# A change to a kernel

A Trainium2 kernel in raw Bass. Each change is traced through the code before it is run; then its result is given, and at the end why.

## The inputs

From the reference program:

~~~python
kernel_name = 'mk_gnn_resnorm_d4_gnn_r8_9f9839'
~~~

The reference program's inputs, by name, type and shape:

~~~text
x: float32 [12500, 128]
src: int32 [200000]
dst: int32 [200000]
edge_attr_128: float32 [200000, 128]
edge_type_16: int32 [200000]
edge_weight: float32 [200000]
L0_gnn_W1: float32 [128, 128]
L0_gnn_W2: float32 [128, 128]
L0_gnn_w_ih: float32 [384, 256]
L0_gnn_w_hh: float32 [384, 128]
L0_gnn_b_ih: float32 [384]
L0_gnn_b_hh: float32 [384]
L1_gnn_relation_weights: float32 [16, 128, 128]
L1_gnn_self_weight: float32 [128, 128]
L1_gnn_bias: float32 [128]
L2_gnn_W_msg: float32 [256, 128]
L2_gnn_b_msg: float32 [128]
L2_gnn_W_upd: float32 [256, 128]
L2_gnn_b_upd: float32 [128]
L2_gnn_gamma: float32 [128]
L2_gnn_beta: float32 [128]
L3_gnn_Wl1: float32 [128, 128]
L3_gnn_Wr1: float32 [128, 128]
L3_gnn_b1: float32 [128]
L3_gnn_Wl2: float32 [128, 128]
L3_gnn_Wr2: float32 [128, 128]
L3_gnn_b2: float32 [128]
~~~

## The kernel

This version passes the check below. Parts that the changes do not touch are left out, as marked.

~~~python
from contextlib import ExitStack
import numpy as np
import concourse.bass as bass
from concourse import mybir
F32 = mybir.dt.float32
I32 = mybir.dt.int32
ALU = mybir.AluOpType
ACT = mybir.ActivationFunctionType
AX = mybir.AxisListType
ds = bass.ds
class Memory:
    pass
# ... lines 13 to 16 left out
        self.credits, self.sp, self.sp_end, self.dve, self.act, self.pe = credits, sp, sp_end, dve, act, pe
P = 128
N = 12500
E = 200000
D = 128
R = 16
NT = -(-N // P)
NPAD = NT * P
NC = -(-E // P)
SLOTS = 16
QUAD = 4
NQ = SLOTS // QUAD
GROUPS = -(-(NC + NT - 1) // SLOTS)
ITEMS = GROUPS * SLOTS
JC = ITEMS // P
W1 = D + 1
NTAB = 8
# ... lines 34 to 38 left out
C_ID, C_IOTA, C_LOW, C_K, C_TRASH, C_BOUND = 0, P, 2 * P, 3 * P, 3 * P + JC, 3 * P + JC + 1
C_TAB = C_BOUND + 1
# ... lines 41 to 51 left out
def column(ap, n):
    return ap.to_broadcast([P, n])
def plan_phase(nc, m, d):
    with ExitStack() as ctx:
        def sb(name, shape, dt=F32):
            return ctx.enter_context(nc.sbuf_tensor(name, shape, dt))
        def ps(name):
            return ctx.enter_context(nc.psum_tensor(name, [P, 512], F32))
        def sem(name):
            return ctx.enter_context(nc.semaphore(name))
# ... lines 62 to 82 left out
        incl = sb("incl", [P, NT])
        first = sb("first", [P, NT])
# ... lines 85 to 90 left out
        chunk = sb("chunk", [P, JC])
# ... lines 92 to 96 left out
        rows = sb("rows", [P, 4, JC, P])
# ... lines 98 to 103 left out
        chain, act_chain = sem("plan_chain"), sem("act_chain")
        row_idx, row_in, start_ps, start_sb = sem("row_idx"), sem("row_in"), sem("start_ps"), sem("start_sb")
        chunk_ready, rows_in, rows_ready, rows_tp, rows_done = (sem("chunk_ready"), sem("rows_in"), sem("rows_ready"),
                                                                 sem("rows_tp"), sem("rows_done"))
# ... lines 108 to 113 stand in the diff
        def _(sp):
            sp.dma_start(firsts_i[:], d["first_dst"].partition_broadcast(P)).then_inc(load_firsts, 16)
            sp.dma_start(consts[:], d["consts"]).then_inc(load_const, 16)
# ... lines 117 to 119 left out
            sp.dma_start(m.x[:, :, 0:D], d["x_pad"].rearrange("(t p) f -> p t f", p=P)).then_inc(load_x, 16)
# ... lines 121 to 132 left out
            sp.dma_start(m.item_tc[:], d["tc_dram"].rearrange("(a b) p -> a (b p)", a=1)).then_inc(tc_row, 16)
            sp.wait_ge(tc_row, 16)
            sp.wait_ge(load_x, 16 * (1 + len(loads)))
        @block.gpsimd
# ... lines 137 to 142 stand in the diff
            pool.indirect_dma_start(out=drow_i[:], out_offset=None, in_=d["dst_rows"],
                                    in_offset=bass.IndirectOffsetOnAxis(ap=lastrow_i[:], axis=0)).then_inc(row_in, 16)
            pool.wait_ge(chunk_ready, 1)
            for j in range(JC):
                pool.indirect_dma_start(out=rows_i[:, j, :], out_offset=None, in_=d["edge_rows"],
                                        in_offset=bass.IndirectOffsetOnAxis(ap=chunk_i[:, j:j + 1], axis=0)).then_inc(rows_in, 16)
                pool.indirect_dma_start(out=rows_w[:, j, :], out_offset=None, in_=d["weight_rows"],
                                        in_offset=bass.IndirectOffsetOnAxis(ap=chunk_i[:, j:j + 1], axis=0)).then_inc(rows_in, 16)
        @block.vector
        def _(dve):
            n = [0]
            def link(ins):
                n[0] += 1
                ins.then_inc(chain, 1)
                dve.wait_ge(chain, n[0])
# ... lines 158 to 175 left out
            link(v.tensor_scalar_add(hi_f[:], start[:, 1:NT + 1], float(P - 1)))
            link(v.tensor_copy(hi_i[:], hi_f[:]))
            link(v.tensor_scalar(hi_s[:], hi_i[:], 7, None, op0=ALU.arith_shift_right))
            link(v.tensor_copy(hi[:], hi_s[:]))
            link(v.tensor_tensor(some[:], start[:, 1:NT + 1], start[:, 0:NT], ALU.is_gt))
            link(v.tensor_tensor(cnt[:], hi[:], lo[:], ALU.subtract))
            link(v.tensor_tensor(cnt[:], cnt[:], some[:], ALU.mult))
# ... lines 183 to 188 stand in the diff
            for j in range(JC):
                link(v.tensor_scalar(mask[:, 0, :], first[:], k[:, j:j + 1], None, op0=ALU.is_le, op1=ALU.add,
                                     accum_out=ntile[:, j:j + 1]))
                link(v.scalar_tensor_tensor(mask[:, 1, :], first[:], k[:, j:j + 1], dg[:], ALU.is_le, ALU.mult,
                                            accum_out=goff[:, j:j + 1]))
            link(v.tensor_scalar(valid[:], k, incl[:, NT - 1:NT], None, op0=ALU.is_lt))
# ... lines 195 to 198 left out
            v.tensor_copy(chunk_i[:], chunk[:]).then_inc(chunk_ready, 1)
# ... lines 200 to 214 left out
        def _(pe):
            ident = consts[:, C_ID:C_ID + P]
# ... lines 217 to 226 left out
            for j in range(JC):
                if j:
                    pe.wait_ge(rows_done, j)
                for a in range(4):
                    last = nc.tensor.transpose(pc[:, a * P:(a + 1) * P], rows[:, a, j, :], ident)
                last.then_inc(rows_tp, 1)
        @block.scalar
        def _(act):
            act.wait_ge(fold_ps, 2)
            nc.scalar.activation(m.fold[:, 0, :], pc[:, 0:3 * D], ACT.Copy)
            nc.scalar.activation(m.fold[:, 1, :], pd[:, 0:3 * D], ACT.Copy).then_inc(fold_sb, 1)
            with act.Fori(0, JC) as j:
                act.wait_ge(rows_tp, j + 1)
# ... lines 240 to 245 stand in the diff
            return ctx.enter_context(nc.sbuf_tensor(name, shape, dt))
        def ps(name, n):
            return ctx.enter_context(nc.psum_tensor(name, [P, n, 512], F32))
        def sem(name):
            return ctx.enter_context(nc.semaphore(name))
        src_row, ps_m, ps_z = ps("ps_src", 2), ps("ps_m", 2), ps("ps_z", 4)
        ohw = sb("ohw", [P, 2, QUAD, P])
        same = sb("same", [P, 2, QUAD, P])
        tmp = sb("tmp", [P, QUAD, P])
        dup = sb("dup", [P, QUAD])
        away = sb("away", [P, QUAD])
        m_sb = sb("m_sb", [P, 2, QUAD, P])
# ... lines 258 to 272 stand in the diff
            zp = m.zeros[:].unsqueeze(1).to_broadcast([P, rows, W1])
            for k in range(NTAB):
                sp.dma_start(d["tables"][k * TROWS:(k + 1) * TROWS, :].rearrange("(p r) f -> p r f", p=P), zp).then_inc(tables_zero, 16)
            sp.sem_inc(m_ready, 2)
            sp.sem_inc(z_ready, 2)
            sp.sem_inc(freed, NQ)
            with sp.Fori(0, GROUPS) as j:
                for q in range(NQ):
                    sp.wait_ge(landed[q], (j + 1) * (QUAD * 16))
                    sp.nop(nofuse=True)
# ... lines 283 to 289 stand in the diff
                    pool.wait_ge(freed, j * NQ + q + NQ - 1)
                    pool.wait_ge(idx_ready, j * NQ + q + 1)
                    pool.wait_ge(z_ready, j * NQ + q + 1 + 2)
                    pool.nop(nofuse=True)
                    for i in range(QUAD):
                        s = q * QUAD + i
                        pool.indirect_dma_start(
                            out=d["tables"], out_offset=bass.IndirectOffsetOnAxis(ap=ix[:, s:s + 1], axis=0),
                            in_=z_sb[:, s, :], in_offset=None, compute_op=ALU.add).then_inc(landed[q], 16)
            for q in range(NQ):
                pool.wait_ge(landed[q], GROUPS * QUAD * 16)
# ... lines 301 to 350 stand in the diff
                    last.then_inc(m_ps, 1)
# ... lines 352 to 360 stand in the diff
            with act.Fori(0, GROUPS) as j:
                for q in range(NQ):
                    b = q % 2
                    t = j * NQ + q
                    act.wait_ge(m_ps, t + 1)
                    nc.scalar.activation(m_sb[:, b].rearrange("p i e -> p (i e)"), ps_m[:, b, :], ACT.Copy).then_inc(m_ready, 1)
                    act.wait_ge(z_ps, t + 1)
# ... lines 368 to 484 stand in the diff
    def link(self, ins):
        self.n += 1
        ins.then_inc(self.sem, 1)
        self.eng.wait_ge(self.sem, self.base + self.n)
    def end(self):
# ... lines 490 to 522 stand in the diff
    c.eng.nop(nofuse=True)
    v.bn_aggr(mv, stats).then_inc(var_ready, 1)
    c.eng.wait_ge(sd_ready, count)
    c.link(v.reciprocal(rs, sd))
    return v.tensor_scalar(out, y, mv[:, 0:1], rs, op0=ALU.subtract, op1=ALU.mult)
def gru_tile(nc, m, d, s):
    v, te, ac = nc.vector, nc.tensor, nc.scalar
    b4, b5, b6, b7 = s.bank
# ... lines 531 to 536 left out
    xs, xT, tout = s.sb("xs", [P, D]), s.sb("xT", [P, P]), s.sb("tout", [P, R * D])
# ... lines 538 to 540 left out
    var_ready, sd_ready, x_ready, xT_ps, xT_ready = (s.sem("var_ready"), s.sem("sd_ready"), s.sem("x_ready"),
                                                     s.sem("xT_ps"), s.sem("xT_ready"))
    prod, ev_act, ev_dve, written = s.sem("prod"), s.sem("ev_act"), s.sem("ev_dve"), s.sem("written")
    ident = m.consts[:, C_ID:C_ID + P]
# ... lines 545 to 550 left out
    def sp(sp, t):
        sp.wait_ge(tab_used, t + 1)
        sp.nop(nofuse=True)
        sp.dma_start(tb[:], d["tables"].rearrange("(k n) f -> n k f", k=NTAB)[ds(t * P, P), :, :]).then_inc(tab_in, 16)
        sp.wait_ge(ev_act, (t + 2) * 2)
        sp.nop(nofuse=True)
        sp.wait_ge(ev_dve, (t + 2) * 3)
        sp.nop(nofuse=True)
        sp.dma_start(d["rel_table"].rearrange("(n r) o -> n (r o)", r=R)[ds(t * P, P), :], tout[:]).then_inc(written, 16)
    def sp_end(sp):
        sp.wait_ge(written, 16 * (NT + 1))
    def dve(dve, t):
        c = Chain(dve, s.chain, t, s.steps)
        x, acc = tile_of(m.x, t), tile_of(m.acc, t)
# ... lines 565 to 611 left out
    def pe(pe, t):
# ... lines 613 to 629 left out
        te.matmul(b6[:, D:2 * D], xt, m.whh[:, 2 * D:3 * D], start=False, stop=True).then_inc(gates, 1)
        pe.wait_ge(x_ready, t + 1)
        te.transpose(b4[:, 0:P], xs[:], ident).then_inc(xT_ps, 1)
        pe.wait_ge(xT_ready, t + 1)
        te.matmul(b6[:, 2 * D:3 * D], ident_ones, m.b1[:], start=True, stop=False)
        te.matmul(b6[:, 2 * D:3 * D], xT[:], m.selfw[:], start=False, stop=True).then_inc(prod, 1)
        for i, bank in enumerate((b5, b7, b4, b5)):
            if i == 3:
                pe.wait_ge(ev_act, t * 2 + 3)
            te.matmul(bank[:], xT[:], m.rel[:, i * 512:(i + 1) * 512], start=True, stop=True).then_inc(prod, 1)
# ... lines 640 to 646 stand in the diff
    var_ready, sd_ready, x_ready, xT_ps, xT_ready = (s.sem("var_ready"), s.sem("sd_ready"), s.sem("x_ready"),
                                                     s.sem("xT_ps"), s.sem("xT_ready"))
    prod, out_ready, written = s.sem("prod"), s.sem("out_ready"), s.sem("written")
    ident = m.consts[:, C_ID:C_ID + P]
    def credits(sp):
        sp.sem_inc(written, 16)
    def sp(sp, t):
        sp.wait_ge(out_ready, t + 1)
        sp.nop(nofuse=True)
        sp.dma_start(d["msg_table"][ds(t * P, P), :], out[:]).then_inc(written, 16)
    def sp_end(sp):
        sp.wait_ge(written, 16 * (NT + 1))
    def dve(dve, t):
        c = Chain(dve, s.chain, t, s.steps)
        x, acc = tile_of(m.x, t), tile_of(m.acc, t)
        c.link(v.tensor_scalar_max(deg[:], m.acc[:, ds(t, 1), D:W1].rearrange("p a f -> p (a f)"), 1.0))
        c.link(v.reciprocal(deg[:], deg[:]))
        v.tensor_scalar_mul(m.inv_deg[:, ds(t, 1)], deg[:], 1.0)
        c.link(v.scalar_tensor_tensor(y[:], acc, 0.0, x, ALU.max, ALU.add))
        c.link(v.tensor_scalar_mul(tile_of(m.acc, t, W1), m.zeros[:], 1.0))
        norm(nc, c, y[:], stats[:], mv[:], var_ready, sd[:], sd_ready, t + 1, rs[:], xs[:]).then_inc(x_ready, 1)
        dve.wait_ge(x_ready, t + 1)
        v.tensor_scalar_mul(x, xs[:], 1.0)
        c.end()
    def act(act, t):
        act.wait_ge(var_ready, t + 1)
        ac.activation(sd[:], mv[:, 1:2], ACT.Sqrt, bias=m.eps[:]).then_inc(sd_ready, 1)
        act.wait_ge(xT_ps, t + 1)
        ac.activation(xT[:], b4[:, 0:P], ACT.Copy).then_inc(xT_ready, 1)
        act.wait_ge(prod, t + 1)
        act.wait_ge(written, (t + 1) * 16)
        ac.activation(out[:], b5[:, 0:D], ACT.Copy).then_inc(out_ready, 1)
    def pe(pe, t):
        pe.wait_ge(x_ready, t + 1)
        te.transpose(b4[:, 0:P], xs[:], ident).then_inc(xT_ps, 1)
        pe.wait_ge(xT_ready, t + 1)
        te.matmul(b5[:, 0:D], m.ones[0:1, 0:P], m.b_msg[:], start=True, stop=False)
        te.matmul(b5[:, 0:D], xT[:], m.wmsg[:, 0, :], start=False, stop=True).then_inc(prod, 1)
# ... lines 685 to 691 stand in the diff
    var_ready, sd_ready, x_ready, mean_ready, mxT_ps, mxT_ready = (
        s.sem("var_ready"), s.sem("sd_ready"), s.sem("x_ready"), s.sem("mean_ready"), s.sem("mxT_ps"), s.sem("mxT_ready"))
    prod, written = s.sem("prod"), s.sem("written")
    ident = m.consts[:, C_ID:C_ID + P]
# ... lines 696 to 704 stand in the diff
        c = Chain(dve, s.chain, t, s.steps)
        x, acc = tile_of(m.x, t), tile_of(m.acc, t)
        v.tensor_scalar_mul(mx[:, D:2 * D], x, 1.0).then_inc(mean_ready, 1)
        v.tensor_scalar(mx[:, 0:D], acc, m.inv_deg[:, ds(t, 1)], None, op0=ALU.mult).then_inc(mean_ready, 1)
        dve.wait_ge(mean_ready, (t + 1) * 2)
        c.link(v.tensor_scalar_mul(tile_of(m.acc, t, W1), m.zeros[:], 1.0))
# ... lines 711 to 716 left out
        dve.wait_ge(written, (t + 1) * 16)
        norm(nc, c, y[:], stats[:], mv[:], var_ready, sd[:], sd_ready, t * 2 + 2, rs[:], xs[:]).then_inc(x_ready, 1)
        dve.wait_ge(x_ready, t + 1)
        v.tensor_scalar_mul(x, xs[:], 1.0)
        c.end()
    def act(act, t):
        act.wait_ge(mxT_ps, t + 1)
        ac.activation(mxT[:], b4[:, 0:2 * P], ACT.Copy).then_inc(mxT_ready, 1)
# ... lines 725 to 730 stand in the diff
        te.transpose(b4[:, P:2 * P], mx[:, D:2 * D], ident).then_inc(mxT_ps, 1)
        pe.wait_ge(mxT_ready, t + 1)
        te.matmul(b5[:, 0:D], m.ones[0:1, 0:P], m.b_upd[:], start=True, stop=False)
        te.matmul(b5[:, 0:D], mxT[:, P:2 * P], m.wupd[:, 0, :], start=False, stop=False)
        te.matmul(b5[:, 0:D], mxT[:, 0:P], m.wupd[:, 1, :], start=False, stop=True).then_inc(prod, 1)
    return TileProgram(credits=credits, sp=sp, sp_end=sp_end, dve=dve, act=act, pe=pe)
def sage1_tile(nc, m, d, s):
    v, te, ac = nc.vector, nc.tensor, nc.scalar
    b4, b5, b6, b7 = s.bank
    mx, mxT, h, hT = s.sb("mx", [P, 2 * D]), s.sb("mxT", [P, 2 * P]), s.sb("h", [P, D]), s.sb("hT", [P, P])
    mean_ready, mxT_ps, mxT_ready, prod, h_ready, hT_ps, hT_ready, own, x_ready, written = (
        s.sem("mean_ready"), s.sem("mxT_ps"), s.sem("mxT_ready"), s.sem("prod"), s.sem("h_ready"), s.sem("hT_ps"),
        s.sem("hT_ready"), s.sem("own"), s.sem("x_ready"), s.sem("written"))
    ident = m.consts[:, C_ID:C_ID + P]
    def credits(sp):
        sp.sem_inc(written, 16)
    def sp(sp, t):
        sp.wait_ge(h_ready, t + 1)
        sp.nop(nofuse=True)
        sp.dma_start(d["h_table"][ds(t * P, P), :], h[:]).then_inc(written, 16)
    def sp_end(sp):
        sp.wait_ge(written, 16 * (NT + 1))
    def dve(dve, t):
        c = Chain(dve, s.chain, t, s.steps)
        x, acc = tile_of(m.x, t), tile_of(m.acc, t)
        v.tensor_scalar_mul(mx[:, D:2 * D], x, 1.0).then_inc(mean_ready, 1)
        v.tensor_scalar(mx[:, 0:D], acc, m.inv_deg[:, ds(t, 1)], None, op0=ALU.mult).then_inc(mean_ready, 1)
        dve.wait_ge(mean_ready, (t + 1) * 2)
        c.link(v.tensor_scalar_mul(tile_of(m.acc, t, W1), m.zeros[:], 1.0))
        dve.wait_ge(own, t + 1)
        v.tensor_tensor(x, x, b7[:, 0:D], ALU.add).then_inc(x_ready, 1)
        c.end()
    def act(act, t):
        act.wait_ge(mxT_ps, t + 1)
        ac.activation(mxT[:], b4[:, 0:2 * P], ACT.Copy).then_inc(mxT_ready, 1)
        act.wait_ge(prod, t + 1)
        act.wait_ge(written, (t + 1) * 16)
        ac.activation(h[:], b5[:, 0:D], ACT.Relu).then_inc(h_ready, 1)
        act.wait_ge(hT_ps, t + 1)
        ac.activation(hT[:], b6[:, 0:P], ACT.Copy).then_inc(hT_ready, 1)
    def pe(pe, t):
        pe.wait_ge(mean_ready, (t + 1) * 2)
        te.transpose(b4[:, 0:P], mx[:, 0:D], ident)
        te.transpose(b4[:, P:2 * P], mx[:, D:2 * D], ident).then_inc(mxT_ps, 1)
# ... lines 775 to 777 left out
        te.matmul(b5[:, 0:D], mxT[:, P:2 * P], m.wr1[:], start=False, stop=True).then_inc(prod, 1)
        pe.wait_ge(h_ready, t + 1)
        te.transpose(b6[:, 0:P], h[:], ident).then_inc(hT_ps, 1)
        pe.wait_ge(hT_ready, t + 1)
        te.matmul(b7[:, 0:D], m.ones[0:1, 0:P], m.b32[:], start=True, stop=False)
        te.matmul(b7[:, 0:D], hT[:], m.wr2[:], start=False, stop=True).then_inc(own, 1)
# ... lines 784 to 790 stand in the diff
        s.sem("var_ready"), s.sem("sd_ready"), s.sem("out_ready"), s.sem("mean_ready"), s.sem("mT_ps"), s.sem("mT_ready"))
    prod, written = s.sem("prod"), s.sem("written")
    ident = m.consts[:, C_ID:C_ID + P]
    def credits(sp):
        sp.sem_inc(written, 16)
    def sp(sp, t):
        sp.wait_ge(out_ready, t + 1)
        sp.nop(nofuse=True)
        sp.dma_start(d["out"][ds(t * P, P), :], out[:]).then_inc(written, 16)
    def sp_end(sp):
        sp.wait_ge(written, 16 * (NT + 1))
    def dve(dve, t):
        c = Chain(dve, s.chain, t, s.steps)
        x, acc = tile_of(m.x, t), tile_of(m.acc, t)
        v.tensor_scalar(mean[:], acc, m.inv_deg[:, ds(t, 1)], None, op0=ALU.mult).then_inc(mean_ready, 1)
        dve.wait_ge(prod, t + 1)
        c.link(v.tensor_tensor(y[:], x, b5[:, 0:D], ALU.add))
        dve.wait_ge(written, (t + 1) * 16)
        norm(nc, c, y[:], stats[:], mv[:], var_ready, sd[:], sd_ready, t + 1, rs[:], out[:]).then_inc(out_ready, 1)
        c.end()
    def act(act, t):
        act.wait_ge(mT_ps, t + 1)
        ac.activation(mT[:], b4[:, 0:P], ACT.Copy).then_inc(mT_ready, 1)
        act.wait_ge(var_ready, t + 1)
        ac.activation(sd[:], mv[:, 1:2], ACT.Sqrt, bias=m.eps[:]).then_inc(sd_ready, 1)
    def pe(pe, t):
        pe.wait_ge(mean_ready, t + 1)
        te.transpose(b4[:, 0:P], mean[:], ident).then_inc(mT_ps, 1)
        pe.wait_ge(mT_ready, t + 1)
        te.matmul(b5[:, 0:D], mT[:], m.wl2[:], start=True, stop=True).then_inc(prod, 1)
    return TileProgram(credits=credits, sp=sp, sp_end=sp_end, dve=dve, act=act, pe=pe)
def program(nc, d):
    with ExitStack() as ctx:
        def sb(name, shape, dt=F32):
# ... lines 825 to 832 stand in the diff
        m.zeros = sb("zeros", [P, W1])
        m.eps = sb("eps", [P, 1])
# ... lines 835 to 837 left out
        m.rel = sb("rel", [P, R * D])
        m.selfw, m.b1 = sb("selfw", [P, D]), sb("b1", [1, D])
        m.wmsg, m.b_msg = sb("wmsg", [P, 2, D]), sb("b_msg", [1, D])
        m.wupd, m.b_upd = sb("wupd", [P, 2, D]), sb("b_upd", [1, D])
        m.gamma, m.beta = sb("gamma", [P, D]), sb("beta", [P, D])
# ... lines 843 to 860 stand in the diff
    a = {k: np.asarray(v) for k, v in inputs.items()}
    slots = (NC + 1) * P
    def padded(v, n, fill):
        out = np.full((n,) + v.shape[1:], fill, v.dtype)
        out[:v.shape[0]] = v
# ... lines 866 to 894 left out
    d["rel_table"] = nc.dram_tensor("rel_table", (NPAD * R, D), F32).ap()
    d["msg_table"] = nc.dram_tensor("msg_table", (NPAD, D), F32).ap()
    d["x3_table"] = nc.dram_tensor("x3_table", (NPAD, D), F32).ap()
    d["h_table"] = nc.dram_tensor("h_table", (NPAD, D), F32).ap()
# ... lines 899 to 902 left out
~~~

## The check

Each version is built for the chip and then run in the instruction-level simulator with its race detector on. The run must end, and the outputs must be finite and agree with the reference within bounds. A version can fail by a data race, a semaphore race, a deadlock, NaN or inf, wrong values, a read of memory that it has not written, or a refusal by the build. The simulator fills memory that was never written with NaN and refuses most reads of bytes that still belong to an earlier tile. The race detector takes semaphore waits and drains, with what follows from them, as order. Queue order serves between TensorE's matmuls and transposes, except in the row-tile case below; on another engine it does not order a compute instruction's write after an earlier compute instruction's read, whatever the distance. It also counts as data races, when nothing orders them, two engines on one PSUM bank and 32-partition quadrant, reads included; two matmuls from different row tiles of one tiling mode into one bank and quadrant; and two Pool instructions in which different Q7 cores both read or both write the same 16 partitions, the cores being counted from each operand's start partition. A wait on an engine's compute instruction covers its earlier compute instructions. Most reads of SBUF or PSUM bytes last written under another tensor's name are refused, padding included.

## Change 1, to the kernel above

~~~diff
--- before.py
+++ after.py
@@ -108,6 +108,7 @@
         tc_ready, tc_ps, tc_sb, tc_dram, tc_row = sem("tc_ready"), sem("tc_ps"), sem("tc_sb"), sem("tc_dram"), sem("tc_row")
         fold_ps, fold_sb = sem("fold_ps"), sem("fold_sb")
         tcol = sb("tcol", [P, 2, JC])
+        groups_f, groups_i = sb("groups_f", [1, NT]), sb("groups_i", [1, NT], I32)
         consts = m.consts
         block = ctx.enter_context(nc.Block())
         @block.sync
@@ -137,6 +138,7 @@
         def _(pool):
             pool.memset(m.ones[:], 1.0)
             pool.memset(m.zeros[:], 0.0)
+            pool.memset(m.items[:, :, ITEMS:ITEMS + SLOTS], 0.0)
             pool.memset(m.eps[:], EPS)
             pool.memset(m.x[:, :, D:W1], 1.0)
             pool.wait_ge(row_idx, 1)
@@ -183,6 +185,12 @@
             link(v.memset(one[:], 1.0))
             link(v.tensor_tensor_scan(incl[:], one[:], cnt[:], 0.0, ALU.mult, ALU.add))
             link(v.tensor_tensor(first[:], incl[:], cnt[:], ALU.subtract))
+            link(v.tensor_scalar_add(groups_f[:], incl[0:1, :], float(SLOTS - 1)))
+            link(v.tensor_copy(groups_i[:], groups_f[:]))
+            link(v.memset(m.tile_steps[:], 0))
+            link(v.tensor_scalar(m.tile_steps[:, 1:NT], groups_i[:, 0:NT - 1], SLOTS.bit_length() - 1, None,
+                                 op0=ALU.arith_shift_right))
+            link(v.memset(m.tile_steps[:, NT:NT + 1], GROUPS))
             link(v.tensor_tensor(g[:], lo[:], first[:], ALU.subtract))
             link(v.tensor_copy(dg[:, 0:1], g[:, 0:1]))
             link(v.tensor_tensor(dg[:, 1:NT], g[:, 1:NT], g[:, 0:NT - 1], ALU.subtract))
@@ -240,6 +248,9 @@
                 act.nop(nofuse=True)
                 nc.scalar.activation(m.items[:, :, ds(j * P, P)], pc[:].rearrange("p (a b) -> p a b", a=4),
                                      ACT.Copy).then_inc(rows_done, 1)
+def load4(nc, engine, ap, top):
+    return nc.values_load_multi_w_load_instructions(ap, engines=(engine,), min_val=0, max_val=top,
+                                                    skip_runtime_bounds_check_because="the plan writes only tiles and chunks that there are")[1]
 def scatter_phase(nc, m, d):
     with ExitStack() as ctx:
         def sb(name, shape, dt=F32):
@@ -258,15 +269,17 @@
         z_sb = sb("z_sb", [P, SLOTS, W1])
         ix = sb("ix", [P, SLOTS], I32)
         src_col = sb("src_col", [P, 2, QUAD])
+        to_trash = sb("to_trash", [P, ITEMS])
+        row_of = sb("row_of", [P, ITEMS])
         src_ready = sem("src_ready")
         tables_zero, rows_ps, same_ready, idx_ready, m_ps, m_ready, z_ps, z_ready = (
             sem("tables_zero"), sem("rows_ps"), sem("same_ready"), sem("idx_ready"),
             sem("m_ps"), sem("m_ready"), sem("z_ps"), sem("z_ready"))
-        ohw_done, chain = sem("ohw_done"), sem("b_chain")
-        freed = sem("freed")
+        ohw_ready, chain = sem("ohw_ready"), sem("b_chain")
+        freed, away_ready = sem("freed"), sem("away_ready")
         landed = [sem(f"landed{q}") for q in range(NQ)]
         block = ctx.enter_context(nc.Block())
-        K = 5
+        K = 3
         @block.sync
         def _(sp):
             rows = TROWS // P
@@ -283,7 +296,6 @@
                     sp.sem_inc(freed, 1)
         @block.gpsimd
         def _(pool):
-            pool.memset(m.acc[:], 0.0)
             pool.wait_ge(tables_zero, 16 * NTAB)
             with pool.Fori(0, GROUPS) as j:
                 for q in range(NQ):
@@ -301,50 +313,60 @@
         @block.vector
         def _(dve):
             v = nc.vector
-            iota = m.consts[:, C_IOTA:C_IOTA + P]
-            low = m.consts[:, C_LOW:C_LOW + P]
+            iota = m.consts[:, C_IOTA:C_IOTA + P].unsqueeze(1).to_broadcast([P, QUAD, P])
+            low = m.consts[:, C_LOW:C_LOW + P].unsqueeze(1).to_broadcast([P, QUAD, P])
             trash = m.consts[:, C_TRASH:C_TRASH + 1]
+            tab = m.consts[:, C_TAB:C_TAB + NTAB].unsqueeze(1).to_broadcast([P, ITEMS // NTAB, NTAB])
+            v.tensor_scalar(to_trash[:], m.items[:, 0, 0:ITEMS], -1.0, trash, op0=ALU.mult, op1=ALU.add).then_inc(chain, 1)
+            v.tensor_tensor(row_of[:].rearrange("p (a b) -> p a b", b=NTAB),
+                            m.items[:, 0, 0:ITEMS].rearrange("p (a b) -> p a b", b=NTAB), tab, ALU.add).then_inc(chain, 1)
+            v.tensor_copy(src_col[:, 0, :], m.items[:, 0, 0:QUAD]).then_inc(src_ready, 1)
+            dve.wait_ge(chain, 2)
             with dve.Fori(0, GROUPS) as j:
                 for q in range(NQ):
                     b = q % 2
                     t = j * NQ + q
                     def link(ins, n):
                         ins.then_inc(chain, 1)
-                        dve.wait_ge(chain, t * K + n)
+                        dve.wait_ge(chain, t * K + 2 + n)
                     k0 = j * SLOTS + q * QUAD
+                    dve.wait_ge(rows_ps, t + 1)
+                    v.tensor_scalar_mul(src_col[:, 1 - b, :], m.items[:, 0, ds(k0 + QUAD, QUAD)], 1.0).then_inc(src_ready, 1)
                     dve.wait_ge(m_ready, t + 1)
-                    v.tensor_scalar_mul(src_col[:, b, :], m.items[:, 0, ds(k0, QUAD)], 1.0).then_inc(src_ready, 1)
-                    for i in range(QUAD):
-                        v.tensor_scalar(ohw[:, b, i, :], iota, m.items[:, 1, ds(k0 + i, 1)], m.items[:, 2, ds(k0 + i, 1)],
-                                        op0=ALU.is_equal, op1=ALU.mult)
-                    dve.wait_ge(rows_ps, t + 1)
+                    dloc = m.items[:, 1, ds(k0, QUAD)].unsqueeze(2).to_broadcast([P, QUAD, P])
+                    w = m.items[:, 2, ds(k0, QUAD)].unsqueeze(2).to_broadcast([P, QUAD, P])
                     src = m.items[:, 0, ds(k0, QUAD)].unsqueeze(2).to_broadcast([P, QUAD, P])
                     v.tensor_tensor(same[:, b], src_row[:, b, :].rearrange("p (i e) -> p i e", i=QUAD), src,
                                     ALU.is_equal).then_inc(same_ready, 1)
+                    link(v.tensor_tensor(ohw[:, b], iota, dloc, ALU.is_equal), 1)
+                    v.tensor_tensor(ohw[:, b], ohw[:, b], w, ALU.mult).then_inc(ohw_ready, 1)
                     dve.wait_ge(same_ready, t + 1)
-                    link(v.tensor_tensor(tmp[:], same[:, b], low.unsqueeze(1).to_broadcast([P, QUAD, P]), ALU.mult), 1)
-                    link(v.tensor_reduce(dup[:], tmp[:], AX.X, ALU.add), 2)
-                    link(v.tensor_scalar(away[:], m.items[:, 0, ds(k0, QUAD)], -1.0, trash, op0=ALU.mult, op1=ALU.add), 3)
-                    link(v.scalar_tensor_tensor(away[:], dup[:], 0.0, away[:], ALU.is_gt, ALU.mult), 4)
+                    link(v.tensor_tensor(tmp[:], same[:, b], low, ALU.mult), 2)
+                    v.tensor_reduce(dup[:], tmp[:], AX.X, ALU.add).then_inc(chain, 1)
                     dve.wait_ge(freed, t + 1)
-                    link(v.tensor_tensor(away[:], away[:], m.items[:, 0, ds(k0, QUAD)], ALU.add), 5)
-                    k = q * QUAD % NTAB
-                    v.tensor_tensor(ix[:, q * QUAD:(q + 1) * QUAD], away[:], m.consts[:, C_TAB + k:C_TAB + k + QUAD],
-                                    ALU.add).then_inc(idx_ready, 1)
+                    dve.wait_ge(chain, t * K + 2 + 3)
+                    v.scalar_tensor_tensor(away[:], dup[:], 0.0, to_trash[:, ds(k0, QUAD)], ALU.is_gt, ALU.mult).then_inc(away_ready, 1)
+                    dve.wait_ge(away_ready, t + 1)
+                    v.tensor_tensor(ix[:, q * QUAD:(q + 1) * QUAD], away[:], row_of[:, ds(k0, QUAD)], ALU.add).then_inc(idx_ready, 1)
         @block.tensor
         def _(pe):
             ident = m.consts[:, C_ID:C_ID + P]
+            def src_rows(b, n):
+                pe.wait_ge(src_ready, n)
+                for i in range(QUAD):
+                    last = nc.tensor.matmul(src_row[:, b, i * P:(i + 1) * P], column(src_col[:, b, i:i + 1], P),
+                                            ident, start=True, stop=True)
+                last.then_inc(rows_ps, 1)
+            src_rows(0, 1)
             with pe.Fori(0, GROUPS) as j:
                 for q in range(NQ):
                     b = q % 2
                     t = j * NQ + q
                     k0 = j * SLOTS + q * QUAD
-                    pe.wait_ge(src_ready, t + 1)
-                    for i in range(QUAD):
-                        last = nc.tensor.matmul(src_row[:, b, i * P:(i + 1) * P], column(src_col[:, b, i:i + 1], P),
-                                                ident, start=True, stop=True)
-                    last.then_inc(rows_ps, 1)
+                    tiles = load4(nc, mybir.EngineType.PE, m.item_tc[0:1, ds(k0, QUAD)], NT - 1)
                     pe.wait_ge(same_ready, t + 1)
+                    src_rows(1 - b, t + 2)
+                    pe.wait_ge(ohw_ready, t + 1)
                     for i in range(QUAD):
                         last = nc.tensor.matmul(ps_m[:, b, i * P:(i + 1) * P], ohw[:, b, i, :], same[:, b, i, :],
                                                 start=True, stop=True)
@@ -352,9 +374,8 @@
                     pe.wait_ge(m_ready, t + 1 + 2)
                     pe.wait_ge(z_ready, t + 1)
                     for i in range(QUAD):
-                        tile = pe.value_load(m.item_tc[0:1, ds(k0 + i, 1)], min_val=0, max_val=NT - 1)
                         last = nc.tensor.matmul(ps_z[:, 2 * b + i // 2, (i % 2) * W1:(i % 2 + 1) * W1], m_sb[:, b, i, :],
-                                                m.x[:, ds(tile, 1), :].rearrange("p a f -> p (a f)"), start=True, stop=True)
+                                                m.x[:, ds(tiles[i], 1), :].rearrange("p a f -> p (a f)"), start=True, stop=True)
                     last.then_inc(z_ps, 1)
         @block.scalar
         def _(act):
@@ -368,117 +389,6 @@
                     act.wait_ge(freed, t + 1)
                     nc.scalar.activation(z_sb[:, q * QUAD:(q + 1) * QUAD, :].rearrange("p (h i) f -> p h (i f)", h=2),
                                          ps_z[:, 2 * b:2 * b + 2, 0:2 * W1], ACT.Copy).then_inc(z_ready, 1)
-def gather_phase(nc, m, d, name, table, idx_row, weighted, edge_mlp):
-    with ExitStack() as ctx:
-        def sb(nm, shape, dt=F32):
-            return ctx.enter_context(nc.sbuf_tensor(f"{name}_{nm}", shape, dt))
-        def sem(nm):
-            return ctx.enter_context(nc.semaphore(f"{name}_{nm}"))
-        rows = sb("rows", [P, SLOTS, W1])
-        oh = sb("oh", [P, SLOTS, P])
-        ix = sb("ix", [P, SLOTS], I32)
-        psum = ctx.enter_context(nc.psum_tensor(f"{name}_sum", [P, QUAD, 512], F32))
-        ix_ready, oh_ready, summed, added = sem("ix_ready"), sem("oh_ready"), sem("summed"), sem("added")
-        gathered = [sem(f"gathered{q}") for q in range(NQ)]
-        if edge_mlp:
-            attr = sb("attr", [P, SLOTS, P])
-            msg = sb("msg", [P, SLOTS, W1])
-            ps_msg = ctx.enter_context(nc.psum_tensor(f"{name}_msg_bank", [P, 2, 512], F32))
-            msg_ps, msg_ready = sem("msg_ps"), sem("msg_ready")
-            attr_in = [sem(f"attr_in{q}") for q in range(NQ)]
-        ones_ready = sem("ones_ready")
-        block = ctx.enter_context(nc.Block())
-        @block.sync
-        def _(sp):
-            sp.sem_inc(summed, SLOTS)
-            sp.sem_inc(added, QUAD)
-            if edge_mlp:
-                sp.sem_inc(msg_ready, 2)
-                with sp.Fori(0, GROUPS) as j:
-                    for q in range(NQ):
-                        sp.wait_ge(summed, j * SLOTS + (q + 1) * QUAD)
-                        sp.nop(nofuse=True)
-                        for i in range(QUAD):
-                            s = q * QUAD + i
-                            chunk = sp.value_load(m.item_tc[0:1, ds(ITEMS + j * SLOTS + s, 1)], min_val=0, max_val=NC)
-                            sp.dma_start(attr[:, s, :], d["attr_t"][ds(chunk, 1), :, :].rearrange("c f e -> (c f) e")
-                                         ).then_inc(attr_in[q], 16)
-        @block.gpsimd
-        def _(pool):
-            pool.memset((msg if edge_mlp else rows)[:, :, D:W1], 1.0).then_inc(ones_ready, 1)
-            with pool.Fori(0, GROUPS) as j:
-                for q in range(NQ):
-                    pool.wait_ge(ix_ready, j * NQ + q + 1)
-                    pool.nop(nofuse=True)
-                    for i in range(QUAD):
-                        s = q * QUAD + i
-                        pool.indirect_dma_start(out=rows[:, s, 0:D], out_offset=None, in_=table,
-                                                in_offset=bass.IndirectOffsetOnAxis(ap=ix[:, s:s + 1], axis=0)
-                                                ).then_inc(gathered[q], 16)
-        def relu_quad(act, t, q):
-            act.wait_ge(msg_ps, t + 1)
-            nc.scalar.activation(msg[:, q * QUAD:(q + 1) * QUAD, 0:D],
-                                 ps_msg[:, q % 2, :].rearrange("p (i f) -> p i f", i=QUAD), ACT.Relu).then_inc(msg_ready, 1)
-        @block.scalar
-        def _(act):
-            with act.Fori(0, GROUPS) as j:
-                for q in range(NQ):
-                    act.wait_ge(summed, j * SLOTS + (q + 1) * QUAD)
-                    act.nop(nofuse=True)
-                    nc.scalar.activation(ix[:, q * QUAD:(q + 1) * QUAD], m.items[:, idx_row, ds(j * SLOTS + q * QUAD, QUAD)],
-                                         ACT.Copy).then_inc(ix_ready, 1)
-                    if edge_mlp and q >= 2:
-                        relu_quad(act, j * NQ + q - 2, q - 2)
-                if edge_mlp:
-                    relu_quad(act, j * NQ + 2, 2)
-                    relu_quad(act, j * NQ + 3, 3)
-        @block.vector
-        def _(dve):
-            v = nc.vector
-            iota = m.consts[:, C_IOTA:C_IOTA + P]
-            with dve.Fori(0, GROUPS) as j:
-                for q in range(NQ):
-                    dve.wait_ge(summed, j * SLOTS + (q + 1) * QUAD)
-                    for i in range(QUAD):
-                        s = q * QUAD + i
-                        k = j * SLOTS + s
-                        if weighted:
-                            v.tensor_scalar(oh[:, s, :], iota, m.items[:, 1, ds(k, 1)], m.items[:, 2, ds(k, 1)],
-                                            op0=ALU.is_equal, op1=ALU.mult).then_inc(oh_ready, 1)
-                        else:
-                            v.tensor_scalar(oh[:, s, :], iota, m.items[:, 1, ds(k, 1)], None,
-                                            op0=ALU.is_equal).then_inc(oh_ready, 1)
-                    tiles = [dve.value_load(m.item_tc[0:1, ds(j * SLOTS + q * QUAD + i, 1)], min_val=0, max_val=NT - 1)
-                             for i in range(QUAD)]
-                    for i in range(QUAD):
-                        k = j * SLOTS + q * QUAD + i
-                        a = m.acc[:, ds(tiles[i], 1), :].rearrange("p a f -> p (a f)")
-                        dve.wait_ge(summed, SLOTS + k + 1)
-                        dve.wait_ge(added, QUAD + k)
-                        v.tensor_tensor(a, a, psum[:, i, 0:W1], ALU.add).then_inc(added, 1)
-        @block.tensor
-        def _(pe):
-            ident = m.consts[:, C_ID:C_ID + P]
-            pe.wait_ge(ones_ready, 1)
-            with pe.Fori(0, GROUPS) as j:
-                for q in range(NQ):
-                    pe.wait_ge(gathered[q], (j + 1) * (QUAD * 16))
-                    if edge_mlp:
-                        pe.wait_ge(attr_in[q], (j + 1) * (QUAD * 16))
-                        pe.wait_ge(msg_ready, j * NQ + q + 1)
-                        for i in range(QUAD):
-                            s = q * QUAD + i
-                            o = ps_msg[:, q % 2, i * P:(i + 1) * P]
-                            nc.tensor.matmul(o, attr[:, s, :], m.wmsg[:, 1, :], start=True, stop=False)
-                            last = nc.tensor.matmul(o, ident, rows[:, s, 0:D], start=False, stop=True)
-                        last.then_inc(msg_ps, 1)
-                        pe.wait_ge(msg_ready, 2 + j * NQ + q + 1)
-                    for i in range(QUAD):
-                        s = q * QUAD + i
-                        pe.wait_ge(oh_ready, j * SLOTS + s + 1)
-                        pe.wait_ge(added, j * SLOTS + s + 1)
-                        nc.tensor.matmul(psum[:, i, 0:W1], oh[:, s, :], (msg if edge_mlp else rows)[:, s, :],
-                                         start=True, stop=True).then_inc(summed, 1)
 class Chain:
     def __init__(self, eng, sem, t, steps):
         self.eng, self.sem, self.base, self.steps, self.n = eng, sem, t * steps, steps, 0
@@ -490,33 +400,149 @@
         assert self.n == self.steps, self.n
 def tile_of(a, t, n=D):
     return a[:, ds(t, 1), 0:n].rearrange("p a f -> p (a f)")
-def tile_phase(nc, m, d, name, steps, body):
+def layer_phase(nc, m, d, name, table, idx_row, weighted, edge_mlp, banks, steps, body):
     with ExitStack() as ctx:
+        def sb(nm, shape, dt=F32):
+            return ctx.enter_context(nc.sbuf_tensor(f"{name}_{nm}", shape, dt))
+        def sem(nm):
+            return ctx.enter_context(nc.semaphore(f"{name}_{nm}"))
         s = Step()
-        s.sb = lambda nm, shape, dt=F32: ctx.enter_context(nc.sbuf_tensor(f"{name}_{nm}", shape, dt))
-        s.sem = lambda nm: ctx.enter_context(nc.semaphore(f"{name}_{nm}"))
-        s.bank = [ctx.enter_context(nc.psum_tensor(f"{name}_bank{i}", [P, 512], F32)) for i in range(4)]
-        s.chain, s.steps = s.sem("chain"), steps
+        s.sb, s.sem = sb, sem
+        sums = ctx.enter_context(nc.psum_tensor(f"{name}_sums", [P, 4, 512], F32))
+        s.bank = [ctx.enter_context(nc.psum_tensor(f"{name}_bank{i}", [P, 512], F32)) for i in range(banks)]
+        s.chain, s.steps = sem("chain"), steps
+        rows = sb("rows", [P, SLOTS, W1])
+        oh = sb("oh", [P, SLOTS, P])
+        ix = sb("ix", [P, SLOTS], I32)
+        ix_ready, oh_eq, oh_ready, summed, added, ones_ready = (
+            sem("ix_ready"), sem("oh_eq"), sem("oh_ready"), sem("summed"), sem("added"), sem("ones_ready"))
+        gathered = [sem(f"gathered{q}") for q in range(NQ)]
+        summand = rows
+        if edge_mlp:
+            attr = sb("attr", [P, SLOTS, P])
+            msg = summand = sb("msg", [P, SLOTS, W1])
+            ps_msg = ctx.enter_context(nc.psum_tensor(f"{name}_msg_bank", [P, 2, 512], F32))
+            msg_ps, msg_ready = sem("msg_ps"), sem("msg_ready")
+            attr_in = [sem(f"attr_in{q}") for q in range(NQ)]
         p = body(nc, m, d, s)
         block = ctx.enter_context(nc.Block())
+        def over_tiles(eng, group, tile):
+            with eng.Fori(0, NT) as t:
+                first = eng.value_load(m.tile_steps[0:1, ds(t, 1)], min_val=0, max_val=GROUPS)
+                end = eng.value_load(m.tile_steps[0:1, ds(t + 1, 1)], min_val=0, max_val=GROUPS)
+                with eng.If(first < end):
+                    with eng.Fori(first, end) as j:
+                        group(j)
+                tile(t)
         @block.sync
         def _(sp):
+            sp.sem_inc(summed, NQ)
+            sp.sem_inc(added, 2 * QUAD)
             p.credits(sp)
-            with sp.Fori(0, NT) as t:
-                p.sp(sp, t)
+            if edge_mlp:
+                sp.sem_inc(msg_ready, 2)
+                with sp.Fori(0, GROUPS) as j:
+                    for q in range(NQ):
+                        chunks = load4(nc, mybir.EngineType.SP, m.item_tc[0:1, ds(ITEMS + j * SLOTS + q * QUAD, QUAD)], NC)
+                        sp.wait_ge(summed, j * NQ + q + 1)
+                        sp.nop(nofuse=True)
+                        for i in range(QUAD):
+                            sp.dma_start(attr[:, q * QUAD + i, :], d["attr_t"][ds(chunks[i], 1), :, :].rearrange("c f e -> (c f) e")
+                                         ).then_inc(attr_in[q], 16)
+            else:
+                with sp.Fori(0, NT) as t:
+                    p.sp(sp, t)
             p.sp_end(sp)
+        @block.gpsimd
+        def _(pool):
+            pool.memset(summand[:, :, D:W1], 1.0).then_inc(ones_ready, 1)
+            if weighted:
+                pool.memset(m.acc[:], 0.0).then_inc(ones_ready, 1)
+            with pool.Fori(0, GROUPS) as j:
+                for q in range(NQ):
+                    pool.wait_ge(ix_ready, j * NQ + q + 1)
+                    pool.nop(nofuse=True)
+                    for i in range(QUAD):
+                        k = q * QUAD + i
+                        pool.indirect_dma_start(out=rows[:, k, 0:D], out_offset=None, in_=table,
+                                                in_offset=bass.IndirectOffsetOnAxis(ap=ix[:, k:k + 1], axis=0)
+                                                ).then_inc(gathered[q], 16)
+        @block.scalar
+        def _(act):
+            def next_ix(j, q):
+                act.wait_ge(summed, NQ + j * NQ + q + 1)
+                act.nop(nofuse=True)
+                nc.scalar.activation(ix[:, q * QUAD:(q + 1) * QUAD],
+                                     m.items[:, idx_row, ds((j + 1) * SLOTS + q * QUAD, QUAD)], ACT.Copy).then_inc(ix_ready, 1)
+            def group(j):
+                for q in range(NQ):
+                    if edge_mlp:
+                        act.wait_ge(msg_ps, j * NQ + q + 1)
+                        nc.scalar.activation(msg[:, q * QUAD:(q + 1) * QUAD, 0:D],
+                                             ps_msg[:, q % 2, :].rearrange("p (i f) -> p i f", i=QUAD), ACT.Relu).then_inc(msg_ready, 1)
+                        if q:
+                            next_ix(j, q - 1)
+                    else:
+                        next_ix(j, q)
+                if edge_mlp:
+                    next_ix(j, NQ - 1)
+            for q in range(NQ):
+                nc.scalar.activation(ix[:, q * QUAD:(q + 1) * QUAD], m.items[:, idx_row, q * QUAD:(q + 1) * QUAD],
+                                     ACT.Copy).then_inc(ix_ready, 1)
+            over_tiles(act, group, lambda t: p.act(act, t))
         @block.vector
         def _(dve):
-            with dve.Fori(0, NT) as t:
-                p.dve(dve, t)
-        @block.scalar
-        def _(act):
-            with act.Fori(0, NT) as t:
-                p.act(act, t)
+            v = nc.vector
+            iota = m.consts[:, C_IOTA:C_IOTA + P].unsqueeze(1).to_broadcast([P, QUAD, P])
+            def group(j):
+                for q in range(NQ):
+                    t = j * NQ + q
+                    k0 = j * SLOTS + q * QUAD
+                    o = oh[:, q * QUAD:(q + 1) * QUAD, :]
+                    dve.wait_ge(summed, t + 1)
+                    dloc = m.items[:, 1, ds(k0, QUAD)].unsqueeze(2).to_broadcast([P, QUAD, P])
+                    if weighted:
+                        w = m.items[:, 2, ds(k0, QUAD)].unsqueeze(2).to_broadcast([P, QUAD, P])
+                        v.tensor_tensor(o, iota, dloc, ALU.is_equal).then_inc(oh_eq, 1)
+                        dve.wait_ge(oh_eq, t + 1)
+                        v.tensor_tensor(o, o, w, ALU.mult).then_inc(oh_ready, 1)
+                    else:
+                        v.tensor_tensor(o, iota, dloc, ALU.is_equal).then_inc(oh_ready, 1)
+                    tiles = load4(nc, mybir.EngineType.DVE, m.item_tc[0:1, ds(k0, QUAD)], NT - 1)
+                    dve.wait_ge(summed, NQ + t + 1)
+                    for i in range(QUAD):
+                        a = m.acc[:, ds(tiles[i], 1), :].rearrange("p a f -> p (a f)")
+                        dve.wait_ge(added, QUAD * t + 2 * QUAD + i)
+                        v.tensor_tensor(a, a, sums[:, 2 * (q % 2) + i // 2, (i % 2) * W1:(i % 2 + 1) * W1],
+                                        ALU.add).then_inc(added, 1)
+            dve.wait_ge(ones_ready, 2 if weighted else 1)
+            over_tiles(dve, group, lambda t: p.dve(dve, t))
         @block.tensor
         def _(pe):
-            with pe.Fori(0, NT) as t:
-                p.pe(pe, t)
+            ident = m.consts[:, C_ID:C_ID + P]
+            def group(j):
+                for q in range(NQ):
+                    t = j * NQ + q
+                    pe.wait_ge(gathered[q], (j + 1) * (QUAD * 16))
+                    if edge_mlp:
+                        pe.wait_ge(attr_in[q], (j + 1) * (QUAD * 16))
+                        pe.wait_ge(msg_ready, t + 1)
+                        for i in range(QUAD):
+                            k = q * QUAD + i
+                            o = ps_msg[:, q % 2, i * P:(i + 1) * P]
+                            nc.tensor.matmul(o, attr[:, k, :], m.wmsg[:, 1, :], start=True, stop=False)
+                            last = nc.tensor.matmul(o, ident, rows[:, k, 0:D], start=False, stop=True)
+                        last.then_inc(msg_ps, 1)
+                        pe.wait_ge(msg_ready, 2 + t + 1)
+                    pe.wait_ge(oh_ready, t + 1)
+                    pe.wait_ge(added, QUAD * t + QUAD)
+                    for i in range(QUAD):
+                        k = q * QUAD + i
+                        last = nc.tensor.matmul(sums[:, 2 * (q % 2) + i // 2, (i % 2) * W1:(i % 2 + 1) * W1],
+                                                oh[:, k, :], summand[:, k, :], start=True, stop=True)
+                    last.then_inc(summed, 1)
+            pe.wait_ge(ones_ready, 1)
+            over_tiles(pe, group, lambda t: p.pe(pe, t))
 def norm(nc, c, y, stats, mv, var_ready, sd, sd_ready, count, rs, out):
     v = nc.vector
     c.link(v.bn_stats(stats, y))
@@ -640,7 +666,7 @@
     return TileProgram(credits=credits, sp=sp, sp_end=sp_end, dve=dve, act=act, pe=pe)
 def rgcn_tile(nc, m, d, s):
     v, te, ac = nc.vector, nc.tensor, nc.scalar
-    b4, b5, b6, b7 = s.bank
+    b4, b5 = s.bank
     xs, deg = s.sb("xs", [P, D]), s.sb("deg", [P, 1])
     y, xT, out = s.sb("y", [P, D]), s.sb("xT", [P, P]), s.sb("out", [P, D])
     stats, mv, sd, rs = s.sb("stats", [P, 6]), s.sb("mv", [P, 2]), s.sb("sd", [P, 1]), s.sb("rs", [P, 1])
@@ -685,7 +711,7 @@
     return TileProgram(credits=credits, sp=sp, sp_end=sp_end, dve=dve, act=act, pe=pe)
 def mlp_tile(nc, m, d, s):
     v, te, ac = nc.vector, nc.tensor, nc.scalar
-    b4, b5, b6, b7 = s.bank
+    b4, b5 = s.bank
     xs = s.sb("xs", [P, D])
     y, mx, mxT = s.sb("y", [P, D]), s.sb("mx", [P, 2 * D]), s.sb("mxT", [P, 2 * P])
     stats, mv, sd, rs = s.sb("stats", [P, 6]), s.sb("mv", [P, 2]), s.sb("sd", [P, 1]), s.sb("rs", [P, 1])
@@ -696,9 +722,7 @@
     def credits(sp):
         sp.sem_inc(written, 16)
     def sp(sp, t):
-        sp.wait_ge(x_ready, t + 1)
-        sp.nop(nofuse=True)
-        sp.dma_start(d["x3_table"][ds(t * P, P), :], xs[:]).then_inc(written, 16)
+        pass
     def sp_end(sp):
         sp.wait_ge(written, 16 * (NT + 1))
     def dve(dve, t):
@@ -725,6 +749,9 @@
         for i in range(2):
             act.wait_ge(var_ready, t * 2 + i + 1)
             ac.activation(sd[:], mv[:, 1:2], ACT.Sqrt, bias=m.eps[:]).then_inc(sd_ready, 1)
+        act.wait_ge(x_ready, t + 1)
+        act.nop(nofuse=True)
+        act.dma_start(d["x3_table"][ds(t * P, P), :], xs[:]).then_inc(written, 16)
     def pe(pe, t):
         pe.wait_ge(mean_ready, (t + 1) * 2)
         te.transpose(b4[:, 0:P], mx[:, 0:D], ident)
@@ -784,7 +811,7 @@
     return TileProgram(credits=credits, sp=sp, sp_end=sp_end, dve=dve, act=act, pe=pe)
 def sage2_tile(nc, m, d, s):
     v, te, ac = nc.vector, nc.tensor, nc.scalar
-    b4, b5, b6, b7 = s.bank
+    b4, b5 = s.bank
     y, mean, mT, out = s.sb("y", [P, D]), s.sb("mean", [P, D]), s.sb("mT", [P, P]), s.sb("out", [P, D])
     stats, mv, sd, rs = s.sb("stats", [P, 6]), s.sb("mv", [P, 2]), s.sb("sd", [P, 1]), s.sb("rs", [P, 1])
     var_ready, sd_ready, out_ready, mean_ready, mT_ps, mT_ready = (
@@ -825,8 +852,9 @@
             return ctx.enter_context(nc.sbuf_tensor(name, shape, dt))
         m = Memory()
         m.x = sb("x", [P, NT, W1])
-        m.items = sb("items", [P, 4, ITEMS])
+        m.items = sb("items", [P, 4, ITEMS + SLOTS])
         m.item_tc = sb("item_tc", [1, 2 * ITEMS], I32)
+        m.tile_steps = sb("tile_steps", [1, NT + 1], I32)
         m.inv_deg = sb("inv_deg", [P, NT])
         m.consts = sb("consts", [P, C_W])
         m.ones = sb("ones", [1, P])
@@ -843,18 +871,13 @@
         m.wl1, m.wr1, m.b31 = sb("wl1", [P, D]), sb("wr1", [P, D]), sb("b31", [1, D])
         m.wl2, m.wr2, m.b32 = sb("wl2", [P, D]), sb("wr2", [P, D]), sb("b32", [1, D])
         plan_phase(nc, m, d)
+        scatter_phase(nc, m, d)
         m.acc = sb("acc", [P, NT, W1])
-        scatter_phase(nc, m, d)
-        gather_phase(nc, m, d, "fwd", d["x_pad"], 0, True, False)
-        tile_phase(nc, m, d, "gru", 12, gru_tile)
-        gather_phase(nc, m, d, "rel", d["rel_table"], 3, False, False)
-        tile_phase(nc, m, d, "rgcn", 6, rgcn_tile)
-        gather_phase(nc, m, d, "mlp", d["msg_table"], 0, False, True)
-        tile_phase(nc, m, d, "upd", 10, mlp_tile)
-        gather_phase(nc, m, d, "hop1", d["x3_table"], 0, False, False)
-        tile_phase(nc, m, d, "sage1", 1, sage1_tile)
-        gather_phase(nc, m, d, "hop2", d["h_table"], 0, False, False)
-        tile_phase(nc, m, d, "sage2", 3, sage2_tile)
+        layer_phase(nc, m, d, "gru", d["x_pad"], 0, True, False, 4, 12, gru_tile)
+        layer_phase(nc, m, d, "rgcn", d["rel_table"], 3, False, False, 2, 6, rgcn_tile)
+        layer_phase(nc, m, d, "mlp", d["msg_table"], 0, False, True, 2, 10, mlp_tile)
+        layer_phase(nc, m, d, "hop1", d["x3_table"], 0, False, False, 4, 1, sage1_tile)
+        layer_phase(nc, m, d, "hop2", d["h_table"], 0, False, False, 2, 3, sage2_tile)
 def kernel(**inputs):
     import concourse.bacc as bacc
     from concourse.bass_utils import run_bass_kernel_spmd as run
~~~

### Trace

1. The hunks, in order.
- Plan: `groups_f`, `groups_i` added. Pool zeroes `m.items[:, :, ITEMS:ITEMS + SLOTS]`. DVE writes `m.tile_steps` from `incl`.
- `load4` is added and replaces single `value_load` calls.
- Scatter: `to_trash`, `row_of`, `ohw_ready` and `away_ready` are new, `K` goes from 5 to 3, `src_col` is prefetched one quad ahead, and the `m.acc` memset is removed.
- `gather_phase` and `tile_phase` become `layer_phase`. PSUM is `sums` (4 banks), 2 or 4 tile banks, and 2 message banks for the mlp. Semaphores `oh_eq`, `summed`, `added`, `ones_ready`. `over_tiles` runs groups and then the tile body on one engine.
- rgcn, mlp and sage2 unpack two banks. The mlp's `x3_table` store moves from SP to ACT.
- `m.items` widens, `m.tile_steps` is new, `m.acc` is allocated after scatter, and five layers are called.

2. Constants: NT = 98, NC = 1563, GROUPS = ceil(1660/16) = 104, ITEMS = 1664, JC = 13. `m.tile_steps[t+1]` = (incl[t] + 15) >> 4, because `SLOTS.bit_length() - 1` is 4. Entry 0 is 0 and entry 98 is 104. Each instruction there goes through `link`, so the memset, the shift and the last memset are ordered. Tile t's items all lie in groups below `tile_steps[t+1]`, so the bounds are right.

3. Is the widened `m.items` read before it is written? The scatter prefetch at j = 103, q = 3 reads `ds(1660 + 4, 4)`, columns 1664 to 1667. `next_ix` in the last group reads up to 1679. Pool's memset covers 1664 to 1679, and ACT writes only 0 to 1663. The reads come in later blocks. Closed by that memset.

4. Scatter chain. Two increments precede the loop. Each quad adds three (ohw compare, tmp, dup), which matches `K = 3` and `t * K + 2 + n`. For t = 0 the waits are 3, 4, 5; for t = 1 they are 6, 7, 8. `away` is read by the `ix` write of quad t and overwritten in quad t+1. A chain wait on the later ohw compare of t+1 covers the earlier DVE instruction. `dup` is rewritten only after `away_ready`. Nothing remains open here.

5. Can the prefetch race or deadlock? At t, DVE waits `rows_ps >= t + 1`, so the matmuls of t-1 no longer read `src_col[:, 1 - b]`. It then raises `src_ready` to t + 2. PE waits `same_ready >= t + 1` before `src_rows(1 - b, t + 2)`, so DVE has read the other `src_row` bank at t-1. The last trip asks for `src_ready` 417, which DVE's 416th quad supplies on top of the initial one. `ohw[:, b]` and `same[:, b]` are overwritten after `m_ready >= t + 1`, which with credit 2 means the ACT copy of t-2 is done. Order and counts hold.

6. The index arithmetic: `row_of` adds table k mod 8, and (16j + 4q + i) mod 8 equals the old `q * QUAD % NTAB` + i. `away` is trash minus source where `dup > 0`. The values agree with the old formula.

7. PSUM counts: gru 4 + 4, rgcn 4 + 2, mlp 4 + 2 + 2, hop1 4 + 4, hop2 4 + 2, at most 8. The printed rgcn and sage2 bodies use only b4 and b5. Some mlp lines are left out. The SBUF total cannot be formed because gru's buffers and some weights are left out.

8. Ring counts in `layer_phase`. `summed` gets credit 4, so `dve.wait_ge(summed, t + 1)` frees `oh` slot q after the matmuls of t-4. `added` gets credit 8, so PE's `QUAD * t + QUAD` means the adds through t-2 are done; `2 * (q % 2)` reuses that same pair of banks. DVE reads one pair while PE writes the other, so no bank is shared. `next_ix` waits for the matmuls of (j, q), which consumed the gather that read `ix`. In the mlp, PE waits for credit 2 on `msg_ready`, and ACT rewrites `msg` only after `msg_ps`, which follows the sum matmuls of t-4 on PE. These all close.

9. `m.acc` is freshly placed over scatter's bytes. Pool zeroes it in the gru layer, and DVE waits `ones_ready >= 2` before its first add. Ownership is right.

10. The mlp store on ACT: `act.wait_ge(x_ready, t + 1)` precedes the DMA from `xs`, and DVE waits `written >= (t + 1) * 16` before rewriting `xs`. With credit 16 one store is in flight. SP waits for all of them in `sp_end`. Closed.

11. The new adjacency on DVE is the accumulation followed by the tile body. Inside `group` each add is preceded by `dve.wait_ge(added, QUAD * t + 2 * QUAD + i)`. At quad t, i = 0 this is 4t + 8, the credit plus every earlier add. At i = 3 it is 4t + 11, which covers the add with i = 2. The add with i = 3 raises `added` to 4t + 12, and DVE waits for that value only at the start of the next quad's adds.

12. When the group loop ends, `tile(t)` comes next. Does its first access to `m.acc` follow a wait on the last add? For rgcn the printed body starts with `Chain(...)`, which issues nothing, and then `c.link(v.tensor_scalar_max(deg[:], m.acc[:, ds(t, 1), D:W1]...` . `link` waits after that instruction, not before it. In mlp, sage1 and sage2 the `acc` read also comes before any wait covering the last add. The old code had the end of a block between gather and tile phase; that separation is gone.

13. Do the two touch the same bytes? The last item of the final group before tile t is index 16·end - 1. It belongs to tile t when incl[t] is a multiple of 16, which some of 97 boundaries should meet. In the last group the last items are padding (at most 1660 are real). If the clamp in the left-out lines gives them tile 97, the last add writes exactly `acc[97]`, read next by tile 97. Where the group straddles two tiles the last add goes to a later tile and the bytes differ, so most tiles are clean.

14. Does DVE's own order serve? The Trainium skill's VectorE page says its DRAIN is not a data-visibility fence and that a same-engine read-after-write needs a semaphore or an intervening op; it measured stale reads without one. The check takes only waits and drains as order on this engine. The printed lines have neither between the add and the read. The gru opening is left out, and its first wait may or may not cover the add, so rgcn is the clear site.

15. Deadlock across the fused order: PE, ACT and DVE each run the same sequence of groups and tile bodies, and Pool and SP feed them through credits as in step 8. No cycle appears.

16. Ranking: the unordered read of `m.acc` after the last add of a group is the only fault found. It depends on item counts at boundaries, but 97 boundaries and the last tile make a hit very likely. Unseen builder behaviour (registers, `load4`, space, a drain at a loop's end) leaves some doubt. The forecast is a data race on `m.acc` between two DVE instructions.

Verdict before the run: it fails with a data race (chance of passing: 13 in 100).

### Result

The version failed with a data race.

~~~text
RaceCondition: Single-core race (core 0)
READ(acc) without proper synchronization with prior op WRITE(acc) which is DVE instruction #8270, but this READ is only synchronized with DVE instructions through #8269.
Prior Instruction I-2473 : DVE TensorTensor out=[dt.float32@acc_set:R[DVE_tmp_2478][[12642, 128], [1, 129]]] in=[dt.float32@acc_set:R[DVE_tmp_2478][[12642, 128], [1, 129]], dt.float32@rgcn_sums_set+1665:[[2048, 128], [1, 129]]] op=AluOpType.add  update:S[rgcn_added]++1
Current Instruction I-2483 : DVE TensorScalarPtr out=[dt.float32@rgcn_deg_set:[[1, 128], [1, 1]]] in=[dt.float32@acc_set:R[DVE_tmp_2491][[12642, 128], [1, 1]], 1] op0=AluOpType.max reverse0=False op1=AluOpType.bypass reverse1=False apply_transpose=False is_tensor_scalar_addr=False is_scalar_tensor_tensor=False is_tensor_tensor_scan=False negate_second_output=False  update:S[rgcn_chain]++1
~~~

## Trying a fix

Steps 11 to 14 found it. `rgcn_sums_set+1665` is 3·512 + 129, the i = 3 operand of an odd quad: WRITE #8270. The wait before that add reaches only #8269, its i = 2 neighbour, and I-2483, the `deg` read of `m.acc`, follows without another wait.

~~~diff
--- before.py
+++ after.py
@@ -516,4 +516,5 @@
                         v.tensor_tensor(a, a, sums[:, 2 * (q % 2) + i // 2, (i % 2) * W1:(i % 2 + 1) * W1],
                                         ALU.add).then_inc(added, 1)
+                dve.wait_ge(added, (j + 1) * SLOTS + 2 * QUAD)
             dve.wait_ge(ones_ready, 2 if weighted else 1)
             over_tiles(dve, group, lambda t: p.dve(dve, t))
~~~

After group j the credit of 8 and 16 adds per group give exactly 16(j + 1) + 8, so the wait counts the last add and asks for nothing later. Being in `group`, it serves all five layers, and a tile without groups is covered by the previous one. No semaphore or space is added, and no deadlock, since DVE itself supplies the count. Later layers have not yet run, and their left-out lines or the moved mlp store may hide a second fault. Chance of passing: 86 in 100.

The patched version passed the check.

The run confirms that ordering the last add before the tile body is enough for the check; the patched version was not run on a chip. It cures the fault in the layers that have it and keeps the fused loops. It also orders one thing that the fault does not need: between two groups of one tile, the next quad's one-hot compare may no longer start before the last add has finished.

## Why change 1 failed

The rule is the check's: on DVE only waits and drains, with what follows from them, count as order, and the message applies it to a read after a write. A wait placed before each add leaves the last add to whatever comes next.

Before the change, gather and tile phase were separate blocks, and the end of a block stood between the last add and the first `acc` read.

A chip could be harmed (not run; the loop's end between the two instructions is not part of the measurement below). The Trainium skill's VectorE page measured stale reads of the tail of a tile that the previous DVE op wrote, and `D:W1` is the last of the 129 columns.

The trace in hindsight. The forecast was right. Steps 11 and 12 decided it, and they hold. Step 13 gave the condition under which the bytes meet; the reported race fits that, though the message prints both tile offsets as registers.

Step 13's last-tile case was conditional on a clamp in left-out lines. Step 14 left gru open for the same reason. The gru layer runs first over the same groups and tiles, and the message names rgcn, which suggests that gru's opening is ordered; the lines that would show it are left out. Step 16's doubts about registers, `load4`, space and a drain at a loop's end are settled: the build went through, no drain saved the read, and with one added wait the patched version passed the check.

To carry over. When two DVE phases once separated by a block end are fused into one loop, check that a wait or a drain orders the first phase's last accesses before any access of the second phase that conflicts with them on the same bytes; waits placed before each write leave the last one uncovered.
